# Graph attention layer with normalised inputs, per-destination edge softmax and residual

A Trainium2 kernel in Tile, and a series of changes to it. Each change is traced through the code, then its result is given.

The kernel normalises and rectifies node features, multiplies them by `wcat` on TensorE into a DRAM `table`, and then walks the edges in groups of 511, four groups to a quad and up to four quads to a super. For each quad GpSimd gathers source rows, VectorE builds one-hot matrices of the destinations, and TensorE forms logits in PSUM. `softmax` takes segment maxima by scans over a whole super, and `sums` then accumulates weighted rows per window of 96 destinations, with `pt`, or `acc` for the groups of the last two quads, carrying the open destination from one group to the next. Python generators interleaved by `together` and `next` fix the order in which instructions are written. The pools' slots and the tracked dependencies order the engines, while `checked` tests the layout assumptions and sets `flag`, which selects the slow path `tile_any_order`.

## The inputs

The reference program's inputs, by name, type and shape:

~~~text
x: float32 [12500, 128]
src: int32 [200000]
dst: int32 [200000]
edge_attr_64: float32 [200000, 64]
L0_gnn_W_node: float32 [128, 128]
L0_gnn_W_edge: float32 [128, 64]
L0_gnn_a: float32 [4, 96]
~~~

## The kernel

This version passes the check below.

~~~python
from contextlib import ExitStack
import concourse.bass as bass
import concourse.tile as tile
from concourse import mybir
from concourse.masks import make_identity
from concourse._compat import with_exitstack
F32 = mybir.dt.float32
BF16 = mybir.dt.bfloat16
I32 = mybir.dt.int32
AF = mybir.ActivationFunctionType
OP = mybir.AluOpType
AX = mybir.AxisListType
P = 128
H, HD = 4, 32
HW = HD + 1
D = H * HD
EPS = 1e-5
SLOPE = 0.2
LN2 = 0.6931471805599453
R_CNT, R_SRC, ROW = H * HW, H * HW + 1, H * HW + 5
J = 4
GE = J * P
NE = GE - 1
WIN = 96
QG = 4
SBG = 16
PIECES = 3
SIDE = PIECES * H
NODE_T = 9
RAW = 4
SETS = max(NODE_T, QG * J)
PAD = 1 << 20
def blocks(total, step):
    return [(i, min(step, total - i)) for i in range(0, total, step)]
@with_exitstack
def kernel_body(
    ctx: ExitStack,
    tc: tile.TileContext,
    x: bass.AP,
    src: bass.AP,
    src_by_edge: bass.AP,
    dst: bass.AP,
    dst_by_edge: bass.AP,
    dst_rows: bass.AP,
    dst_ends: bass.AP,
    edge_t: bass.AP,
    w_node: bass.AP,
    w_node_t: bass.AP,
    w_edge2: bass.AP,
    a_cols: bass.AP,
    out: bass.AP,
    N: int,
    E: int,
):
    nc = tc.nc
    NP = x.shape[0]
    G = dst_rows.shape[0]
    NT = NP // P
    assert NT * P == NP >= N + WIN and x.shape[1] == D == P
    consts = ctx.enter_context(tc.tile_pool(name="consts", bufs=1))
    dram = ctx.enter_context(tc.tile_pool(name="dram", bufs=1, space=bass.MemoryType.DRAM))
    table = dram.tile([NP, ROW], F32, name="table")
    side = dram.tile([NP, SIDE], BF16, name="side")
    ident = consts.tile([P, P], F32, name="ident")
    make_identity(nc, ident)
    eps = consts.tile([P, 1], F32, name="eps")
    nc.vector.memset(eps, EPS)
    part = consts.tile([P, 1], F32, name="part")
    nc.gpsimd.iota(part, pattern=[[0, 1]], base=0, channel_multiplier=1,
                   allow_small_or_imprecise_dtypes=True)
    lane = consts.tile([P, WIN], F32, name="lane")
    nc.gpsimd.iota(lane, pattern=[[1, WIN]], base=0, channel_multiplier=0,
                   allow_small_or_imprecise_dtypes=True)
    ones = consts.tile([P, P], F32, name="ones")
    nc.vector.memset(ones, 1.0)
    srci = consts.tile([P, G, J], I32, name="srci")
    slot = consts.tile([P, G, J], F32, name="slot")
    node_at = consts.tile([P, G], F32, name="node_at")
    is_last = consts.tile([P, G, J], BF16, name="is_last")
    base = consts.tile([1, G], I32, name="base")
    cont = consts.tile([1, G], F32, name="cont")
    thru = consts.tile([1, G], F32, name="thru")
    flag = consts.tile([1, 1], I32, name="flag")
    quads = blocks(G, QG)
    nq = len(quads)
    raw = RAW
    assert raw == 4 <= nq
    g_raw = sum(quads[raw - 1])
    gath = ctx.enter_context(tc.tile_pool(name="gath", bufs=8))
    GA = {}
    def gather(q, rows, width):
        g0, m = quads[q]
        ga = GA[q] = gath.tile([P, QG, J, ROW], F32, name="ga")
        for i in range(m):
            n = -(-min(E - (g0 + i) * NE + 1, GE) // P)
            if n < J:
                nc.vector.memset(ga[:, i, n:, :], 0.0)
            for j in range(n):
                nc.gpsimd.indirect_dma_start(
                    out=ga[:, i, j, 0:width], out_offset=None, in_=rows,
                    in_offset=bass.IndirectOffsetOnAxis(ap=srci[:, g0 + i, j:j + 1], axis=0))
    def together(*steps):
        steps = list(steps)
        while steps:
            steps = [st for st in steps if next(st, steps) is not steps]
    by_tile = lambda d, t0, T: d.rearrange("(p t) c -> p t c", p=P)[:, t0:t0 + T, :]
    with tc.manual_schedule():
        nc.sync.dma_start(srci[:, :g_raw], src_by_edge[:, :g_raw])
        for q in range(raw):
            gather(q, x, D)
        wcat = consts.tile([P, ROW], F32, name="wcat")
        heads_of = lambda t: t[:, 0:H * HW].rearrange("p (h w) -> p h w", w=HW)
        wblk = consts.tile([P, 2 * H], F32, name="wblk")
        with tc.tile_pool(name="prep", bufs=1) as prep, tc.tile_pool(
            name="prep_ps", bufs=1, space=bass.MemoryType.PSUM
        ) as prep_ps:
            wn = prep.tile([P, D], F32, name="wn")
            nc.scalar.dma_start(wn, w_node)
            we = prep.tile([P, P], F32, name="we")
            nc.scalar.dma_start(we, w_edge2)
            ab = prep.tile([P, 3, H], F32, name="ab")
            nc.scalar.dma_start(ab, a_cols)
            nc.vector.memset(wcat, 0.0)
            nc.scalar.dma_start(heads_of(wcat)[:, :, 0:HD],
                                w_node_t.rearrange("p (h d) -> p h d", d=HD))
            ws_ps = prep_ps.tile([P, 2, H], F32, name="ws_ps")
            nc.tensor.matmul(ws_ps, wn, ab[:, 0:2, :], start=True, stop=True)
            we_ps = prep_ps.tile([P, H], F32, name="we_ps")
            nc.tensor.matmul(we_ps, we, ab[:, 2, :], start=True, stop=True)
            nc.vector.tensor_copy(wcat[:, R_SRC:R_SRC + H], ws_ps[:, 0, :])
            nc.vector.tensor_copy(heads_of(wcat)[:, :, HD], ws_ps[:, 1, :])
            nc.vector.memset(wblk, 0.0)
            half = P // 2
            nc.vector.tensor_copy(wblk[0:half, 0:H], we_ps[0:half, :])
            nc.vector.tensor_copy(wblk[half:P, H:2 * H], we_ps[half:P, :])
        def statistics(pool, rows, T):
            assert nc.vector.BN_STATS_DIM == 6
            stats = pool.tile([P, SETS, 6], F32, name="stats")
            for t in range(T):
                nc.vector.bn_stats(stats[:, t, :], rows[:, t, :])
                if t % 3 == 2 or t == T - 1:
                    yield
            two = stats[:, :T, :].rearrange("p t (o k) -> p t o k", k=3)
            both = pool.tile([P, SETS, 2], F32, name="both")
            nc.vector.tensor_tensor(both[:, :T, :], two[:, :, 0, 1:3], two[:, :, 1, 1:3], op=OP.add)
            apart = pool.tile([P, SETS], F32, name="apart")
            nc.vector.tensor_tensor(apart[:, :T], two[:, :, 0, 1], two[:, :, 1, 1], op=OP.subtract)
            nc.vector.scalar_tensor_tensor(apart[:, :T], apart[:, :T], D / 4, apart[:, :T],
                                           op0=OP.mult, op1=OP.mult)
            nc.vector.tensor_tensor(apart[:, :T], apart[:, :T], both[:, :T, 1], op=OP.add)
            rstd = pool.tile([P, SETS], F32, name="rstd")
            nc.scalar.activation(rstd[:, :T], apart[:, :T], AF.Sqrt, bias=eps, scale=1 / D)
            nc.vector.reciprocal(rstd[:, :T], rstd[:, :T])
            shift = pool.tile([P, SETS], F32, name="shift")
            nc.vector.scalar_tensor_tensor(shift[:, :T], both[:, :T, 0], -0.5, rstd[:, :T],
                                           op0=OP.mult, op1=OP.mult)
            return rstd, shift
        def scaled(to, rows, T, rstd, shift):
            for t in range(T):
                nc.scalar.activation(to[:, t, :], rows[:, t, :], AF.Relu,
                                     bias=shift[:, t:t + 1], scale=rstd[:, t:t + 1])
                if t % 3 == 2 or t == T - 1:
                    yield
        RAWS = {}
        def gathered_inputs(q):
            return GA[q][:, :quads[q][1]].rearrange("p g j r -> p (g j) r")[:, :, 0:D]
        def raw_statistics(pool, q):
            RAWS[q] = yield from statistics(pool, gathered_inputs(q), quads[q][1] * J)
        def raw_scaled(q):
            rows = gathered_inputs(q)
            yield from scaled(rows, rows, quads[q][1] * J, *RAWS.pop(q))
        def several(n, *steps):
            k = 0
            for st in steps:
                for _ in st:
                    k += 1
                    if k % n == 0:
                        yield
        def converted(q, psum, turn_pool, copy):
            ga = GA[q]
            m = quads[q][1]
            made = []
            def turned_over(i):
                hT_ps = psum.tile([P, 512], F32, name="acc")
                hT_ps = hT_ps.rearrange("p (j e) -> p j e", j=J)
                for j in range(J):
                    nc.tensor.transpose(hT_ps[:, j, :], ga[:, i, j, 0:D], ident)
                hT = turn_pool.tile([P, J, P], F32, name="hT_e", bufs=2)
                copy(hT, hT_ps)
                made.append(hT)
            turned_over(0)
            for i in range(m):
                yield
                if i + 1 < m:
                    turned_over(i + 1)
                for k in range(J // 2):
                    row_ps = psum.tile([P, 512], F32, name="acc")
                    row_ps = row_ps.rearrange("p (j e) -> p j e", j=2)
                    for j in range(2):
                        nc.tensor.matmul(row_ps[:, j, :ROW], made[i][:, 2 * k + j, :],
                                         wcat, start=True, stop=True)
                    nc.scalar.copy(ga[:, i, 2 * k:2 * k + 2, :], row_ps[:, :, :ROW])
            rows = ga[:, :m].rearrange("p g j r -> p (g j) r")
            nc.scalar.copy(
                rows[:, :, 0:H * HW].rearrange("p t (h w) -> p t h w", w=HW)[:, :, :, HD],
                ones[:, 0:1].unsqueeze(2).to_broadcast([P, m * J, H]))
            nc.scalar.copy(rows[:, :, R_CNT], ones[:, 0:m * J])
            yield
        stay = ctx.enter_context(tc.tile_pool(name="stay", bufs=1))
        raw_pool = ctx.enter_context(tc.tile_pool(name="raw", bufs=2))
        load = ctx.enter_context(tc.tile_pool(name="load", bufs=3))
        EA, DB, PW = {}, {}, {}
        first = stay.tile([1, G], F32, name="first")
        last = stay.tile([1, G], F32, name="last")
        def fetch_edges(q):
            g0, m = quads[q]
            ea = EA[q] = load.tile([P, QG, 2, P], F32, name="ea")
            nc.sync.dma_start(ea[:, :m], edge_t[:, g0:g0 + m])
            db = DB[q] = load.tile([WIN, QG, GE], I32, name="db", bufs=2)
            nc.sync.dma_start(db[:, :m, :], dst.rearrange("(g e) -> g e", e=GE)[g0:g0 + m]
                              .unsqueeze(0).to_broadcast([WIN, m, GE]))
        with tc.tile_pool(name="node", bufs=2) as node, tc.tile_pool(
            name="node_ps", bufs=2, space=bass.MemoryType.PSUM
        ) as node_ps, tc.tile_pool(name="index", bufs=1) as index, tc.tile_pool(
            name="index_ps", bufs=1, space=bass.MemoryType.PSUM
        ) as index_ps:
            di = index.tile([P, G, J], I32, name="di")
            ends_i = index.tile([1, 2, G], I32, name="ends_i")
            nc.scalar.dma_start(ends_i, dst_ends)
            nc.scalar.dma_start(di, dst_by_edge)
            nc.scalar.dma_start(srci[:, g_raw:], src_by_edge[:, g_raw:])
            def indexed():
                own = index.tile([1, G], F32, name="own")
                nc.vector.tensor_copy(own, ends_i[:, 0, :])
                nc.vector.tensor_copy(last, ends_i[:, 1, :])
                nc.vector.tensor_copy(first, own)
                nc.vector.memset(first[:, 0:1], 0.0)
                yield
                nc.vector.tensor_copy(base, first)
                nc.vector.memset(cont[:, 0:1], 0.0)
                nc.vector.tensor_tensor(cont[:, 1:G], own[:, 1:G], last[:, 0:G - 1],
                                        op=OP.is_equal)
                yield
                nc.vector.tensor_tensor(thru, own, last, op=OP.is_equal)
                nc.vector.tensor_tensor(thru, thru, cont, op=OP.mult)
                wide_ps = []
                for k, of in enumerate((first, last)):
                    w = index_ps.tile([P, G], F32, name=f"wide{k}")
                    nc.tensor.matmul(w, ones[0:1, :], of, start=True, stop=True)
                    wide_ps.append(w)
                yield
                nc.vector.tensor_scalar(node_at, wide_ps[0], part, None, op0=OP.add)
                yield
                nc.vector.tensor_tensor(slot, di, wide_ps[0].unsqueeze(2).to_broadcast([P, G, J]),
                                        op=OP.subtract)
                yield
                nc.vector.tensor_tensor(is_last, di,
                                        wide_ps[1].unsqueeze(2).to_broadcast([P, G, J]),
                                        op=OP.is_equal)
                yield
                nc.vector.tensor_scalar(slot[0:1, :, 0], cont, -1.0, None, op0=OP.add)
                nc.vector.tensor_copy(is_last[0:1, :, 0], thru)
                yield
            ends = [3, 6]
            sizes = ends + [n for _, n in blocks(NT - 2 * sum(ends), NODE_T)] + ends[::-1]
            sets = [(sum(sizes[:k]), T) for k, T in enumerate(sizes)]
            assert NT > 2 * sum(ends)
            XT, HN, MV = {}, {}, {}
            tgt = node.tile([P, NT, H], F32, name="tgt", bufs=1)
            def load_nodes(b):
                if b < len(sets):
                    t0, T = sets[b]
                    XT[b] = node.tile([P, NODE_T, D], F32, name="xt", bufs=5)
                    nc.sync.dma_start(XT[b][:, :T, :], by_tile(x, t0, T))
            def node_statistics(b):
                if b < len(sets):
                    MV[b] = yield from statistics(node, XT[b], sets[b][1])
            def node_scaled(b):
                if b < len(sets):
                    HN[b] = node.tile([P, NODE_T, D], F32, name="hn", bufs=2)
                    yield from scaled(HN[b], XT.pop(b), sets[b][1], *MV.pop(b))
            waiting = []
            def turn_nodes(b, t1, m, row):
                hT_ps = node_ps.tile([P, 512], F32, name="hT_ps")
                hT_ps = hT_ps[:, 0:3 * P].rearrange("p (t e) -> p t e", e=P)
                for t in range(m):
                    nc.tensor.transpose(hT_ps[:, t, :], HN[b][:, t1 + t, :], ident)
                hT = node.tile([P, 3, P], F32, name="hT")
                nc.vector.tensor_copy(hT[:, :m, :], hT_ps[:, :m, :])
                waiting.append((b, t1, m, hT, row))
            def node_values():
                b, t1, m, hT, row = waiting.pop(0)
                row_ps = node_ps.tile([P, 512], F32, name="row_ps")
                row_ps = row_ps[:, 0:3 * 160].rearrange("p (t r) -> p t r", r=160)
                for t in range(m):
                    nc.tensor.matmul(row_ps[:, t, :ROW], hT[:, t, :], wcat, start=True, stop=True)
                nc.scalar.copy(row[:, t1:t1 + m, :], row_ps[:, :m, :ROW])
                t0, T = sets[b]
                if t1 + m < T:
                    return
                one = row[:, :T, 0:H * HW].rearrange("p t (h w) -> p t h w", w=HW)[:, :, :, HD]
                nc.vector.tensor_copy(tgt[:, t0:t0 + T, :], one)
                nc.vector.memset(one, 1.0)
                nc.vector.memset(row[:, :T, R_CNT:R_CNT + 1], 1.0)
                nc.sync.dma_start(by_tile(table, t0, T), row[:, :T, :])
            def pieces():
                tp = node.tile([P, NT, PIECES, H], BF16, name="tp", bufs=1)
                for k in range(PIECES):
                    nc.vector.tensor_copy(tp[:, :, k, :], tgt)
                    if k < PIECES - 1:
                        nc.vector.tensor_tensor(tgt, tgt, tp[:, :, k, :], op=OP.subtract)
                nc.sync.dma_start(side.rearrange("(p t) c -> p (t c)", p=P),
                                  tp.rearrange("p t k h -> p (t k h)"))
            for b in range(4):
                load_nodes(b)
            together(node_statistics(0))
            together(node_statistics(1), node_scaled(0))
            index_steps = indexed()
            norm_raw = several(1, raw_statistics(raw_pool, 0), raw_scaled(0))
            for b, (t0, T) in enumerate(sets):
                load_nodes(b + 4)
                if b >= len(sets) - 3 and b - len(sets) + 3 < min(2, nq):
                    fetch_edges(b - len(sets) + 3)
                row = node.tile([P, NODE_T, ROW], F32, name="row")
                later = node_statistics(b + 2)
                soon = node_scaled(b + 1)
                for t1, m in blocks(T, 3):
                    turn_nodes(b, t1, m, row)
                    if len(waiting) > 1:
                        node_values()
                    next(later, None)
                    next(soon, None)
                    if 4 <= b < 8:
                        next(index_steps, None)
                    if b >= len(sets) - 5:
                        next(norm_raw, None)
                together(later, soon)
            node_values()
            pieces()
            together(index_steps)
            together(norm_raw)
    per = SBG // QG
    ends = [2, 2], [3, 3, 2, 2, 2, 2]
    amid = max(nq - sum(ends[0]) - sum(ends[1]), 0)
    supers = []
    for m in ends[0] + [n for _, n in blocks(amid, per)] + ends[1]:
        q0 = sum(supers[-1]) if supers else 0
        supers += [(q0, min(m, nq - q0))] if q0 < nq else []
    of_quad = {q: s for s, (q0, m) in enumerate(supers) for q in range(q0, q0 + m)}
    assert sorted(of_quad) == list(range(nq))
    with tc.tile_pool(name="work", bufs=2) as work, \
            tc.tile_pool(name="turned", bufs=1) as turned, \
            tc.tile_pool(name="ps", bufs=1, space=bass.MemoryType.PSUM) as ps:
        XW, LG, AT, U, DR = {}, {}, {}, {}, {}
        const_ps = ps.tile([P, WIN + G + QG * H], F32, name="const_ps")
        lane_ps, node_ps = const_ps[:, 0:WIN], const_ps[:, WIN:WIN + G]
        share_ps = const_ps[0:WIN, WIN + G:].rearrange("p (g h) -> p g h", h=H)
        nc.vector.tensor_copy(lane_ps, lane)
        nc.vector.tensor_copy(node_ps, node_at)
        tops = consts.tile([1, H, len(supers) + 1], F32, name="tops")
        nc.vector.memset(tops, 0.0)
        def groups(s):
            q0, m = supers[s]
            g0 = quads[q0][0]
            return g0, quads[q0 + m - 1][0] + quads[q0 + m - 1][1] - g0
        def window(g):
            return nc.values_load(
                base[0:1, g:g + 1], engines=[mybir.EngineType.SP], min_val=0, max_val=N - 1,
                skip_runtime_bounds_check_because="a destination, which is a node")
        def fetch_windows(q):
            g0, m = quads[q]
            pw = PW[q] = load.tile([WIN, QG, SIDE], BF16, name="pw")
            xw = XW[q] = work.tile([WIN, QG, D], F32, name="xw", bufs=8)
            at = [window(g0 + i) for i in range(m)]
            for i in range(m):
                nc.sync.dma_start(pw[:, i, :], side[bass.ds(at[i], WIN), :])
            for i in range(m):
                nc.sync.dma_start(xw[:, i, :], x[bass.ds(at[i], WIN), :])
        def fetch(q):
            if q not in EA:
                fetch_edges(q)
            fetch_windows(q)
            if q not in GA:
                gather(q, table, ROW)
        def fetch_rows(s):
            g0, m = groups(s)
            dr = DR[s] = turned.tile([SBG * H, NE + 2], I32, name="dr", bufs=2)
            nc.sync.dma_start(dr[0:H * m, :],
                              dst_rows[g0:g0 + m, :].unsqueeze(0).to_broadcast([H, m, NE + 2]))
        def open_logits(q):
            if q == supers[of_quad[q]][0]:
                fetch_rows(of_quad[q])
            if q + 2 < nq:
                fetch(q + 2)
            AT[q] = work.tile([WIN, QG, GE], BF16, name="at")
            LG[q] = ps.tile([P, QG, J, PIECES, H], F32, name="lg")
        def logits(q, i):
            g0, m = quads[q]
            if i >= m:
                return
            ea, db, at, lg = EA[q], DB[q], AT[q], LG[q]
            sw = PW[q][:, i, :]
            nc.vector.tensor_tensor(
                at[:, i, :], node_ps[0:WIN, g0 + i:g0 + i + 1].to_broadcast([WIN, GE]), db[:, i, :],
                op=OP.is_equal)
            for w in range(2):
                for j in (2 * w, 2 * w + 1):
                    nc.tensor.matmul(lg[:, i, j].rearrange("p k h -> p (k h)"),
                                     at[:, i, j * P:(j + 1) * P], sw,
                                     start=i + j == 0, stop=False, skip_group_check=True)
                nc.tensor.matmul(lg[:, i, 2 * w:2 * w + 2, 0, :], ea[:, i, w, :], wblk,
                                 start=False, stop=True, skip_group_check=True)
        def add_sources(q):
            s = of_quad[q]
            g0, m = quads[q]
            s0, sm = groups(s)
            if s not in U:
                U[s] = turned.tile([P, J, SBG * H], F32, name="U", bufs=2)
            u = U[s][:, :, 0:sm * H].rearrange("p j (h g) -> p g j h", h=H)[:, g0 - s0:g0 - s0 + m]
            st = work.tile([P, QG, J, H], F32, name="st")
            nc.vector.tensor_reduce(st[:, :m], LG[q][:, :m].rearrange("p g j k h -> p g j h k"),
                                    AX.X, OP.add)
            nc.vector.tensor_tensor(u, st[:, :m], GA[q][:, :m, :, R_SRC:R_SRC + H], op=OP.add)
            for kept in (EA, DB, PW, AT, LG):
                del kept[q]
        class acc_pool:
            @staticmethod
            def tile(shape, dtype, name):
                return ps.tile(shape, dtype, name=name, bufs=3)
        XS = {}
        def softmax(s):
            g0, m = groups(s)
            u = U.pop(s)
            R = m * H
            dr = DR.pop(s)
            kp = turned.tile([SBG * H, GE + 1], F32, name="kp")
            nc.vector.tensor_tensor(kp[:R, 1:GE], dr[:R, 1:NE + 1], dr[:R, 0:NE], op=OP.is_equal)
            nc.vector.memset(kp[:R, GE:GE + 1], 0.0)
            same, same_next = kp[:R, 1:GE], kp[:R, 2:GE + 1]
            t_ps = ps.tile([SBG * H, GE], F32, name="t_ps")
            for j in range(J):
                nc.tensor.transpose(t_ps[:R, j * P:(j + 1) * P], u[:, j, :R], ident)
            low = turned.tile([P, NE], F32, name="low")
            nc.scalar.mul(low[:R], t_ps[:R, 1:GE], SLOPE)
            yield
            att = t_ps[:R, 1:GE]
            nc.vector.tensor_tensor(att, att, low[:R], op=OP.max)
            run = turned.tile([SBG * H, GE], F32, name="run")
            nc.vector.memset(run[:R, 0:1], 0.0)
            run_e = run[:R, 1:GE]
            nc.vector.tensor_tensor_scan(run_e, same, att, initial=0.0, op0=OP.mult, op1=OP.max)
            ex_ps = ps.tile([P, 2 * J * SBG * H], F32, name="ex_ps", bufs=2)
            other = ex_ps[:, J * SBG * H:]
            row_ps = other[0:1, 0:R]
            nc.tensor.matmul(row_ps, run[:R, GE - 1:GE], ident[:R, :R], start=True, stop=True)
            yield
            ends = turned.tile([1, H, SBG + 1], F32, name="ends")
            nc.vector.tensor_copy(ends[:, :, 0], tops[:, :, s])
            for h in range(H):
                nc.vector.tensor_tensor_scan(ends[:, h, 1:m + 1], thru[:, g0:g0 + m],
                                             row_ps[:, h * m:(h + 1) * m], initial=tops[:, h, s:s + 1],
                                             op0=OP.mult, op1=OP.max)
            nc.vector.tensor_copy(tops[:, :, s + 1], ends[:, :, m])
            into = turned.tile([1, SBG * H], F32, name="into")
            nc.vector.tensor_tensor(into[:, :R].rearrange("o (h g) -> o h g", h=H), ends[:, :, 0:m],
                                    cont[:, g0:g0 + m].unsqueeze(1).to_broadcast([1, H, m]), op=OP.mult)
            col_ps = other[0:R, 0:1]
            nc.tensor.matmul(col_ps, into[:, :R], ones[0:1, 0:1], start=True, stop=True)
            yield
            col = turned.tile([SBG * H, 1], F32, name="col")
            nc.vector.tensor_copy(col[:R], col_ps)
            nc.vector.tensor_tensor_scan(run_e, same, att, initial=col[:R], op0=OP.mult, op1=OP.max)
            top = turned.tile([SBG * H, NE], F32, name="top")
            half = NE // 2
            nc.vector.tensor_tensor_scan(top[:R, half:][:, ::-1], same_next[:, half:][:, ::-1],
                                         run_e[:, half:][:, ::-1], initial=0.0,
                                         op0=OP.mult, op1=OP.max)
            nc.vector.tensor_tensor_scan(top[:R, 0:half][:, ::-1], same_next[:, 0:half][:, ::-1],
                                         run_e[:, 0:half][:, ::-1], initial=top[:R, half:half + 1],
                                         op0=OP.mult, op1=OP.max)
            ex = turned.tile([SBG * H, GE], F32, name="ex")
            nc.vector.memset(ex[:R, 0:1], 0.0)
            nc.vector.tensor_tensor(ex[:R, 1:GE], att, top[:R], op=OP.subtract)
            nc.scalar.activation(ex[:R, 1:GE], ex[:R, 1:GE], AF.Exp)
            fac = turned.tile([SBG * H, 1], F32, name="fac")
            nc.scalar.activation(fac[:R], top[:R, 0:1], AF.Exp, bias=col[:R], scale=-1.0)
            nc.vector.scalar_tensor_tensor(run_e, same_next, 0.0, top[:R],
                                           op0=OP.is_equal, op1=OP.mult)
            diag = turned.tile([SBG * H, SBG * H], F32, name="diag")
            nc.vector.tensor_scalar(diag[:R, :R], ident[:R, :R], fac[:R], None, op0=OP.mult)
            yield
            for j in range(J):
                nc.tensor.transpose(ex_ps[:, j * SBG * H:j * SBG * H + R], ex[:R, j * P:(j + 1) * P],
                                    ident[:R, :R])
            other = acc_pool.tile([P, 512], F32, name="acc")
            fac_ps = other[:, 0:R]
            nc.tensor.matmul(fac_ps, ones[:R, :], diag[:R, :R], start=True, stop=True)
            facs = turned.tile([P, SBG * H], F32, name="facs", bufs=2)
            nc.scalar.copy(facs[:, :R], fac_ps)
            top_ps = other[:, 512 - J * SBG * H:].rearrange("p (j r) -> p j r", j=J)[:, :, 0:R]
            for j in range(J):
                nc.tensor.transpose(top_ps[:, j, :], run[:R, j * P:(j + 1) * P], ident[:R, :R])
            xs = turned.tile([P, J, SBG * H], F32, name="xs", bufs=2)
            nc.scalar.copy(xs[:, :, 0:R], top_ps)
            XS[s] = ex_ps[:, 0:J * SBG * H].rearrange("p (j r) -> p j r", j=J), xs, facs
            yield
        begun = []
        state = {}
        def complete():
            division = state.pop("division", None)
            if begun:
                complete_group(*begun.pop())
            if division:
                divide(*division)
        def complete_group(q, i, ga, hot, pt, acc, fc):
            g0, m = quads[q]
            g = g0 + i
            if g:
                before = state["before"]
                nc.vector.tensor_tensor(
                    ga[0:1, i, 0, 0:H * HW].rearrange("p (h w) -> p h w", w=HW),
                    before[WIN:WIN + 1, 0:H * HW].rearrange("p (h w) -> p h w", w=HW),
                    fc.unsqueeze(2).to_broadcast([1, H, HW]), op=OP.mult)
                nc.scalar.copy(ga[0:1, i, 0, R_CNT:R_CNT + 1], before[WIN:WIN + 1, R_CNT:R_CNT + 1])
            nc.tensor.matmul(acc, hot[:, i, 0, :], ga[:, i, 0, :], start=False, stop=True)
            nc.scalar.copy(pt[:, i, :], acc)
            state["before"] = acc if q >= nq - FREE else pt[:, i, :]
            if i == m - 1 or q == nq - 1:
                lo = i if q == nq - 1 else 0
                den = work.tile([WIN, QG, H], F32, name="den")
                nc.scalar.activation(den[:, lo:i + 1, :], pt[0:WIN, lo:i + 1, R_SRC:R_SRC + H],
                                     AF.Exp, scale=-1.0)
                state["division"] = q, pt, den, lo, i + 1
        FREE = 2
        HOT = {}
        def marks(q):
            g0, m = quads[q]
            hot = work.tile([P, QG, J, WIN + 1], F32, name="hot", bufs=3)
            nc.scalar.copy(hot[:, :m, :, WIN], is_last[:, g0:g0 + m, :])
            if q >= nq - FREE:
                for i in range(m):
                    for j in range(J):
                        nc.gpsimd.tensor_scalar(hot[:, i, j, 0:WIN], lane, slot[:, g0 + i, j:j + 1],
                                                None, op0=OP.is_equal)
            return hot
        def sums(q):
            g0, m = quads[q]
            s = of_quad[q]
            s0, sm = groups(s)
            ga = GA.pop(q)
            heads = lambda t: t[:, :, 0:sm * H].rearrange("p j (h g) -> p j h g", h=H)
            ex, xs, facs = XS[s]
            fc = facs[WIN:WIN + 1, 0:sm * H].rearrange("p (h g) -> p h g", h=H)
            pt = work.tile([WIN + 1, QG, ROW], F32, name="pt", bufs=3)
            hot = HOT.pop(q) if q in HOT else marks(q)
            for i in range(m):
                nc.scalar.copy(ga[:, i, :, R_SRC:R_SRC + H], heads(xs)[:, :, :, g0 - s0 + i])
            for i in range(m):
                g = g0 + i
                if q == nq - 1 - FREE and i == 1:
                    for k in range(FREE):
                        HOT[nq - FREE + k] = marks(nq - FREE + k)
                val = ga[:, i, :, 0:H * HW].rearrange("p j (h w) -> p j h w", w=HW)
                nc.vector.tensor_tensor(
                    val, val, heads(ex)[:, :, :, g - s0].unsqueeze(3).to_broadcast([P, J, H, HW]),
                    op=OP.mult)
                if q < nq - FREE:
                    nc.vector.tensor_tensor(
                        hot[:, i, :, 0:WIN], lane_ps.unsqueeze(1).to_broadcast([P, J, WIN]),
                        slot[:, g, :].unsqueeze(2).to_broadcast([P, J, WIN]), op=OP.is_equal)
                acc = ps.tile([P, 512], F32, name="acc", bufs=3)[0:WIN + 1, 0:ROW]
                for j in range(1, J):
                    nc.tensor.matmul(acc, hot[:, i, j, :], ga[:, i, j, :], start=j == 1, stop=False)
                complete()
                begun.append((q, i, ga, hot, pt, acc, fc[:, :, g - s0]))
                yield
        def divide(q, pt, den, lo, hi):
            n = hi - lo
            xw = XW[q][:, lo:hi]
            pt = pt[0:WIN, lo:hi]
            den = den[:, lo:hi]
            others = work.tile([WIN, QG], F32, name="others")
            nc.vector.tensor_scalar(others[:, :n], pt[:, :, R_CNT], -1.0, float(E),
                                    op0=OP.mult, op1=OP.add)
            nc.vector.tensor_tensor(den, den, others[:, :n].unsqueeze(2).to_broadcast([WIN, n, H]),
                                    op=OP.mult)
            val = pt[:, :, 0:H * HW].rearrange("p g (h w) -> p g h w", w=HW)
            nc.vector.tensor_tensor(den, den, val[:, :, :, HD], op=OP.add)
            nc.vector.reciprocal(share_ps[:, :n, :], den)
            res = work.tile([WIN, QG, D], F32, name="res")
            nc.vector.tensor_tensor(
                res[:, :n, :].rearrange("p g (h d) -> p g h d", d=HD), val[:, :, :, 0:HD],
                share_ps[:, :n, :].unsqueeze(3).to_broadcast([WIN, n, H, HD]), op=OP.mult)
            add = nc.gpsimd if nq - 1 > q >= nq - 1 - FREE else nc.vector
            add.tensor_tensor(res[:, :n, :], res[:, :n, :], xw, op=OP.add)
            for i in range(n):
                nc.sync.dma_start(out[bass.ds(window(quads[q][0] + lo + i), WIN), :], res[:, i, :])
        def all_logits(q):
            flush()
            open_logits(q)
            for i in range(QG):
                logits(q, i)
                yield
            state["logits"] = q
        def flush():
            if "logits" in state:
                add_sources(state.pop("logits"))
        def late(q, copy=nc.scalar.copy):
            return [converted(q, acc_pool, work, copy)]
        def normed(q):
            return several(2, raw_statistics(raw_pool, q), raw_scaled(q))
        def checked():
            bad = turned.tile([1, 2, G], F32, name="bad")
            nc.vector.tensor_tensor(bad[:, 0, :], last, first, op=OP.subtract)
            yield
            nc.vector.tensor_scalar(bad[:, 0, :], bad[:, 0, :], float(WIN - 1), None, op0=OP.is_gt)
            yield
            nc.vector.tensor_tensor(bad[:, 1, 1:G], first[:, 1:G], first[:, 0:G - 1],
                                    op=OP.subtract)
            yield
            nc.vector.tensor_scalar(bad[:, 1, 1:G], bad[:, 1, 1:G], float(WIN), None, op0=OP.is_gt)
            nc.vector.tensor_scalar(bad[:, 1, 0:1], first[:, G - 1:G], float(N - WIN), None,
                                    op0=OP.is_lt)
            yield
            fell = turned.tile([P, -(-G // P)], F32, name="fell")
            nc.vector.memset(fell, 0.0)
            for k, (g0, n) in enumerate(blocks(G, P)):
                rows = turned.tile([P, NE + 1], I32, name="rows")
                nc.scalar.dma_start(rows[:n], dst_rows[g0:g0 + n, 0:NE + 1])
                yield
                falls = turned.tile([P, NE], F32, name="low")
                nc.vector.tensor_tensor(falls[:n], rows[:n, 1:NE + 1], rows[:n, 0:NE], op=OP.is_lt)
                nc.vector.tensor_reduce(fell[:n, k:k + 1], falls[:n], AX.X, OP.max)
                yield
            fell_ps = acc_pool.tile([P, 512], F32, name="acc")[0:1, 0:fell.shape[1]]
            nc.tensor.matmul(fell_ps, ones[:, 0:1], fell, start=True, stop=True)
            worst = turned.tile([1, 3], F32, name="worst")
            nc.vector.tensor_reduce(worst[:, 1:2], fell_ps, AX.X, OP.max)
            yield
            nc.vector.tensor_reduce(worst[:, 0:1], bad.rearrange("o b g -> o (b g)"), AX.X, OP.max)
            yield
            nc.vector.tensor_tensor(worst[:, 2:3], worst[:, 0:1], worst[:, 1:2], op=OP.add)
            nc.vector.tensor_scalar(worst[:, 2:3], worst[:, 2:3], 0.5, None, op0=OP.is_gt)
            nc.vector.tensor_copy(flag, worst[:, 2:3])
            yield
        def softmax_next(s):
            flush()
            yield from softmax(s)
        with tc.manual_schedule():
            for q in range(min(2, nq)):
                fetch(q)
            on_vector = nc.vector.tensor_copy
            together(*late(0, on_vector), normed(1))
            together(*late(1, on_vector), all_logits(0), normed(2))
            for q in range(1, supers[0][1]):
                together(all_logits(q), raw_statistics(raw_pool, 3))
            check_steps = checked()
            for s, (q0, m) in enumerate(supers):
                ahead = list(range(q0 + m, sum(supers[s + 1]))) if s + 1 < len(supers) else []
                now, ahead = ahead[:1], ahead[1:]
                together(*([sums(q0 - 1)] if s else late(2) + [raw_scaled(3)]),
                         *map(all_logits, now), softmax_next(s))
                for k in range(m - 1):
                    now, ahead = ahead[:1], ahead[1:]
                    together(sums(q0 + k), *map(all_logits, now))
                    if s > 4:
                        next(check_steps, None)
                for a in ahead:
                    together(all_logits(a))
                if not s:
                    complete()
                    together(*late(3))
            flush()
            together(sums(nq - 1))
            complete()
            complete()
            together(check_steps)
            redo = nc.values_load(flag[0:1, 0:1], min_val=0, max_val=1)
    with tc.If(redo > 0):
        tile_any_order(tc, x, src, dst, edge_t, table, side, wblk, ident, part, out, by_tile, E)
@with_exitstack
def tile_any_order(ctx, tc, x, src, dst, edge_t, table, side, wblk, ident, part, out, by_tile, E):
    nc = tc.nc
    NP, EP = x.shape[0], src.shape[0]
    NT = NP // P
    pool = ctx.enter_context(tc.tile_pool(name="any", bufs=1))
    psum = ctx.enter_context(tc.tile_pool(name="any_ps", bufs=1, space=bass.MemoryType.PSUM))
    dram = ctx.enter_context(tc.tile_pool(name="any_dram", bufs=1, space=bass.MemoryType.DRAM))
    states = dram.tile([NP + P, ROW], F32, name="states")
    zero = pool.tile([P, 9, ROW], F32, name="zero")
    nc.vector.memset(zero, 0.0)
    for t0, T in blocks(NT, 9):
        nc.sync.dma_start(by_tile(states[0:NP], t0, T), zero[:, :T, :])
    nc.sync.dma_start(states[NP:NP + P, :], zero[:, 0, :])
    trash = pool.tile([P, 1], F32, name="trash")
    nc.vector.tensor_scalar(trash, part, float(NP), None, op0=OP.add)
    mid = pool.tile([P, 1], F32, name="mid")
    nc.vector.memset(mid, 63.0 * LN2)
    power = pool.tile([P, 1], F32, name="power")
    nc.scalar.activation(power, part, AF.Exp, bias=mid, scale=-LN2)
    bound = pool.tile([P, 1], F32, name="bound")
    nc.vector.tensor_scalar(bound, power, 2.5, None, op0=OP.mult)
    pairs = edge_t.rearrange("k g w p -> k (g w) p")
    src_c = src.rearrange("(c p o) -> c p o", p=P, o=1)
    dst_c = dst.rearrange("(c p o) -> c p o", p=P, o=1)
    with tc.For_i(0, EP // (2 * P), 1) as pair:
        eT = pool.tile([P, 1, P], F32, name="any_eT")
        nc.sync.dma_start(eT, pairs[:, bass.ds(pair, 1), :])
        lg = psum.tile([P, 2, H], F32, name="any_lg")
        nc.tensor.matmul(lg, eT[:, 0, :], wblk, start=True, stop=True)
        for c in range(2):
            si = pool.tile([P, 1], I32, name="any_si")
            di = pool.tile([P, 1], I32, name="any_di")
            nc.sync.dma_start(si, src_c[bass.ds(pair * 2 + c, 1)].rearrange("c p o -> (c p) o"))
            nc.sync.dma_start(di, dst_c[bass.ds(pair * 2 + c, 1)].rearrange("c p o -> (c p) o"))
            dfl = pool.tile([P, 1], F32, name="any_df")
            nc.vector.tensor_scalar(dfl, di, float(NP - 1), None, op0=OP.min)
            nc.vector.tensor_copy(di, dfl)
            ga = pool.tile([P, ROW], F32, name="any_ga")
            tg = pool.tile([P, SIDE], BF16, name="any_tg")
            st = pool.tile([P, ROW], F32, name="any_st")
            for o, i, ix in ((ga, table, si), (tg, side, di),
                             (st, states[0:NP], di)):
                nc.gpsimd.indirect_dma_start(
                    out=o, out_offset=None, in_=i,
                    in_offset=bass.IndirectOffsetOnAxis(ap=ix[:, 0:1], axis=0))
            dT = psum.tile([P, P], F32, name="any_dT")
            nc.tensor.transpose(dT, dfl.to_broadcast([P, P]), ident)
            same = pool.tile([P, P], F32, name="any_same")
            nc.vector.tensor_tensor(same, dT, dfl.to_broadcast([P, P]), op=OP.is_equal)
            att = pool.tile([P, H], F32, name="any_att")
            nc.vector.tensor_tensor(att, lg[:, c, :], ga[:, R_SRC:R_SRC + H], op=OP.add)
            for k in range(PIECES):
                nc.vector.tensor_tensor(att, att, tg[:, k * H:(k + 1) * H],
                                        op=OP.add)
            nc.vector.scalar_tensor_tensor(att, att, SLOPE, att, op0=OP.mult, op1=OP.max)
            aT = psum.tile([P, H, P], F32, name="any_aT")
            for h in range(H):
                nc.tensor.transpose(aT[:, h, :], att[:, h:h + 1].to_broadcast([P, P]), ident)
            masked = pool.tile([P, H, P], F32, name="any_masked")
            nc.vector.tensor_tensor(masked, aT, same.unsqueeze(1).to_broadcast([P, H, P]), op=OP.mult)
            top = pool.tile([P, H], F32, name="any_top")
            nc.vector.tensor_reduce(top, masked, AX.X, OP.max)
            old = st[:, R_SRC:R_SRC + H]
            nc.vector.tensor_tensor(top, top, old, op=OP.max)
            ex = pool.tile([P, 2, H], F32, name="any_ex")
            nc.vector.tensor_tensor(ex[:, 0, :], att, top, op=OP.subtract)
            nc.vector.tensor_tensor(ex[:, 1, :], old, top, op=OP.subtract)
            nc.scalar.activation(ex, ex, AF.Exp)
            val = ga[:, 0:H * HW].rearrange("p (h w) -> p h w", w=HW)
            nc.vector.tensor_tensor(val, val, ex[:, 0, :].unsqueeze(2).to_broadcast([P, H, HW]),
                                    op=OP.mult)
            nc.vector.tensor_copy(ga[:, R_SRC:R_SRC + 1], power)
            sums = psum.tile([P, ROW], F32, name="any_sums")
            nc.tensor.matmul(sums[:, 0:R_SRC + 1], same, ga[:, 0:R_SRC + 1], start=True, stop=True)
            acc = st[:, 0:H * HW].rearrange("p (h w) -> p h w", w=HW)
            nc.vector.tensor_tensor(acc, acc, ex[:, 1, :].unsqueeze(2).to_broadcast([P, H, HW]),
                                    op=OP.mult)
            nc.vector.tensor_tensor(st[:, 0:R_SRC], st[:, 0:R_SRC], sums[:, 0:R_SRC], op=OP.add)
            nc.vector.tensor_copy(old, top)
            late = pool.tile([P, 2], F32, name="any_late")
            nc.vector.tensor_tensor(late[:, 0:1], dfl, trash, op=OP.subtract)
            nc.vector.scalar_tensor_tensor(late[:, 1:2], sums[:, R_SRC:R_SRC + 1], bound,
                                           late[:, 0:1], op0=OP.is_lt, op1=OP.mult)
            ati = pool.tile([P, 1], I32, name="any_ati")
            nc.vector.tensor_tensor(ati, late[:, 1:2], trash, op=OP.add)
            nc.gpsimd.indirect_dma_start(
                out=states, out_offset=bass.IndirectOffsetOnAxis(ap=ati[:, 0:1], axis=0),
                in_=st, in_offset=None)
    for t0, T in blocks(NT, 9):
        tab = pool.tile([P, 9, ROW], F32, name="any_tab")
        nc.sync.dma_start(tab[:, :T, :], by_tile(states[0:NP], t0, T))
        xt = pool.tile([P, 9, D], F32, name="any_xt")
        nc.sync.dma_start(xt[:, :T, :], by_tile(x, t0, T))
        others = pool.tile([P, 9], F32, name="any_others")
        nc.vector.tensor_scalar(others[:, :T], tab[:, :T, R_CNT], -1.0, float(E),
                                op0=OP.mult, op1=OP.add)
        den = pool.tile([P, 9, H], F32, name="any_den")
        nc.scalar.activation(den[:, :T, :], tab[:, :T, R_SRC:R_SRC + H], AF.Exp, scale=-1.0)
        nc.vector.tensor_tensor(den[:, :T, :], den[:, :T, :],
                                others[:, :T].unsqueeze(2).to_broadcast([P, T, H]), op=OP.mult)
        val = tab[:, :T, 0:H * HW].rearrange("p t (h w) -> p t h w", w=HW)
        nc.vector.tensor_tensor(den[:, :T, :], den[:, :T, :], val[:, :, :, HD], op=OP.add)
        nc.vector.reciprocal(den[:, :T, :], den[:, :T, :])
        res = pool.tile([P, 9, D], F32, name="any_res")
        nc.vector.tensor_tensor(
            res[:, :T, :].rearrange("p t (h d) -> p t h d", d=HD), val[:, :, :, 0:HD],
            den[:, :T, :].unsqueeze(3).to_broadcast([P, T, H, HD]), op=OP.mult)
        nc.vector.tensor_tensor(res[:, :T, :], res[:, :T, :], xt[:, :T, :], op=OP.add)
        nc.sync.dma_start(by_tile(out, t0, T), res[:, :T, :])
_INS = ['x', 'src', 'dst', 'edge_attr_64', 'L0_gnn_W_node', 'L0_gnn_W_edge', 'L0_gnn_a']
def laid_out(x, src, dst, edge, w_node, w_edge, a):
    import numpy as np
    N, E = x.shape[0], src.shape[0]
    G = -(-E // NE)
    NP = -(-(N + WIN) // P) * P
    fill = G * NE - E
    def grouped(v, pad):
        v = np.concatenate([v, np.full((fill, *v.shape[1:]), pad, v.dtype)])
        v = v.reshape(G, NE, *v.shape[1:])
        return np.concatenate([np.full((G, 1, *v.shape[2:]), pad, v.dtype), v], 1)
    by_edge = lambda v: np.ascontiguousarray(v.reshape(G, J, P).transpose(2, 0, 1))
    minus = np.full(1, -1, dst.dtype)
    places = grouped(dst, PAD)
    before = np.concatenate([minus, places[:-1, -1]])
    after = np.concatenate([places[1:, 1], minus])
    ends = np.stack([places[:, 1], np.concatenate([places[:-1, -1], dst[-1:]])])
    sources = grouped(src, 0)
    et = grouped(edge, 0).reshape(G, 2, 2, P, edge.shape[1]).transpose(2, 4, 0, 1, 3)
    et = et.reshape(P, G, 2, P)
    cols = np.zeros((D, 3, H), a.dtype)
    for h in range(H):
        cols[h * HD:(h + 1) * HD, :, h] = a[h].reshape(3, HD).T
    return {
        "x": np.concatenate([x, np.zeros((NP - N, D), x.dtype)]),
        "src": sources.reshape(-1),
        "src_by_edge": by_edge(sources),
        "dst": places.reshape(-1),
        "dst_by_edge": by_edge(places),
        "dst_rows": np.concatenate([before[:, None], places[:, 1:], after[:, None]], 1),
        "dst_ends": ends[None],
        "edge_t": et,
        "w_node": w_node,
        "w_node_t": w_node.T,
        "w_edge2": np.concatenate([w_edge, w_edge], 1),
        "a_cols": cols,
    }
def kernel(**inputs):
    import numpy as _np
    import concourse.bacc as _bacc
    import concourse.tile as _tile
    from concourse import mybir as _mybir
    from concourse.bass_utils import run_bass_kernel_spmd as _run
    nc = _bacc.Bacc("TRN2", target_bir_lowering=False, num_devices=1)
    arrays, args = {}, []
    for name, v in laid_out(*[_np.asarray(inputs[n]) for n in _INS]).items():
        v = _np.ascontiguousarray(v)
        arrays[f"in_{name}_dram"] = v
        args.append(nc.dram_tensor(f"in_{name}_dram", v.shape, _mybir.dt.from_np(v.dtype), kind="ExternalInput").ap())
    N, E = inputs["x"].shape[0], inputs["src"].shape[0]
    args.append(nc.dram_tensor("out_0_dram", arrays["in_x_dram"].shape, _mybir.dt.float32, kind="ExternalOutput").ap())
    with _tile.TileContext(nc) as tc:
        kernel_body(tc, *args, N, E)
    r = _run(nc, [arrays], core_ids=[0])
    return r.results[0]["out_0_dram"][:N]
~~~

## The check

Each version is built for the chip and then run in the instruction-level simulator with its race detector on. The run must end, and the outputs must be finite and agree with the reference within bounds. A version can fail by a data race (a PSUM bank conflict among them), a semaphore race, a deadlock, NaN or inf, wrong values, a read of memory that it has not written, or a refusal by the build. The simulator fills memory that was never written with NaN and refuses most reads of bytes that still belong to an earlier tile. Tile gives a tile its slot at its first write; tiles of one tag take their slots in the order in which the code first writes them, while other ready work may be reordered; a deadlock over slots is found when the kernel is built.

## Change 1, to the kernel above

~~~diff
--- before.py
+++ after.py
@@ -552,7 +552,8 @@
             ex, xs, facs = XS[s]
             fc = facs[WIN:WIN + 1, 0:sm * H].rearrange("p (h g) -> p h g", h=H)
             pt = work.tile([WIN + 1, QG, ROW], F32, name="pt", bufs=3)
-            hot = HOT.pop(q) if q in HOT else marks(q)
+            hot = work.tile([P, QG, J, WIN + 1], F32, name="hot")
+            nc.scalar.copy(hot[:, :m, :, WIN], is_last[:, g0:g0 + m, :])
             for i in range(m):
                 nc.scalar.copy(ga[:, i, :, R_SRC:R_SRC + H], heads(xs)[:, :, :, g0 - s0 + i])
             for i in range(m):
~~~

The change makes `sums` request a fresh `hot` for every quad and copy `is_last` into its last column, in place of taking the tile from `HOT` or `marks`. Two things are to be checked: whether columns `0:WIN` of `hot` are written for every quad before the matmuls read them, and whether the requests for `hot` in `sums` and `marks` can share the tag's slots.

In `sums`, `hot[:, i, :, 0:WIN]` is written only under `if q < nq - FREE:`. For quads `nq - 2` and `nq - 1`, `marks` compares into tiles of its own, and `sums` stores them in `HOT`, which no line reads any more. The fresh `hot` of those quads receives column `WIN` alone, so the matmuls on `hot[:, i, j, :]` would read 96 columns that nothing wrote. That is a fault, but one of the run.

`sums` requests `name="hot"` from `work` without `bufs`, so it takes the pool's `bufs=2`. `marks` requests the same name from the same pool with `bufs=3`. A tag shares one set of slots, and its count cannot be both 2 and 3. `sums(0)` makes the first request, with two. Quad `nq - 3` has four groups, so `sums(nq - 3)` reaches `i == 1` and calls `marks(nq - 2)`, which asks for three. The build refuses that request while the Python body is still being traced, before any unwritten column can be read.

Verdict: the build refuses it.

Result: the version was refused by the build.

~~~text
AssertionError: In a pool, same tags must have the same bufs, align_bytes and offset, but bufs 3 != 2 or align_bytes 32 != 32 or offset None != None for hot
  line 662, in kernel_body: together(*([sums(q0 - 1)] if s else late(2) + [raw_scaled(3)]),
  line 105, in together: steps = [st for st in steps if next(st, steps) is not steps]
  line 563, in sums: HOT[nq - FREE + k] = marks(nq - FREE + k)
  line 538, in marks: hot = work.tile([P, QG, J, WIN + 1], F32, name="hot", bufs=3)
~~~

## Change 2, to the kernel above

~~~diff
--- before.py
+++ after.py
@@ -539,9 +539,9 @@
             nc.scalar.copy(hot[:, :m, :, WIN], is_last[:, g0:g0 + m, :])
             if q >= nq - FREE:
                 for i in range(m):
-                    for j in range(J):
-                        nc.gpsimd.tensor_scalar(hot[:, i, j, 0:WIN], lane, slot[:, g0 + i, j:j + 1],
-                                                None, op0=OP.is_equal)
+                    nc.gpsimd.tensor_tensor(
+                        hot[:, i, :, 0:WIN], lane.unsqueeze(1).to_broadcast([P, J, WIN]),
+                        slot[:, g0 + i, :].unsqueeze(2).to_broadcast([P, J, WIN]), op=OP.is_equal)
             return hot
         def sums(q):
             g0, m = quads[q]
~~~

The change replaces the `J` `nc.gpsimd.tensor_scalar` comparisons per group in `marks` with one `nc.gpsimd.tensor_tensor` over broadcast views of `lane` and `slot`. Two things are to be checked: whether the broadcast views pair each element of `hot[:, i, :, 0:WIN]` with the same lane and slot as before, and whether every operand lies in memory that GpSimd can access.

`lane.unsqueeze(1).to_broadcast([P, J, WIN])` gives element (p, j, w) the value `lane[p, w]`, and the view of `slot` gives it `slot[p, g0 + i, j]`. Each removed call compared `lane` with the scalar `slot[:, g0 + i, j:j + 1]` into `hot[:, i, j, 0:WIN]`. The 4 · 96 pairs per partition are the same.

`hot` comes from `work`, `lane` and `slot` from `consts`, all in SBUF. The Trainium skill, under "GPSIMD Engine Reference", gives GpSimd no access to PSUM. The PSUM copy `lane_ps` is not named here, so every operand is reachable.

What decides is the operation. All three operands are `F32` and the operator is `OP.is_equal`. With a floating-point result, GpSimd's two-tensor form performs only addition, subtraction, multiplication and power. A comparison has no path there; the other such call, in `divide`, uses `OP.add`. `sums(nq - 3)` at `i == 1` calls `marks(nq - 2)`, where `q >= nq - FREE` holds, and the build refuses the instruction.

Verdict: the build refuses it.

Result: the version was refused by the build.

~~~text
AssertionError: tensor_tensor on nc.gpsimd: is_equal with in0 dt.float32, in1 dt.float32 and out dt.float32 has no Pool-engine datapath: with a floating-point out the Pool engine runs only pow, or add, subtract and mult on floating-point inputs (neuron-cc: NCC_IBIR766 "the Pool engine only supports pow/add/subtract/mult for float TensorTensor", or NCC_IXCG966 / NCC_IXCG083 when in0 is a 32- or 64-bit integer); use nc.vector.tensor_tensor
  line 661, in kernel_body: together(*([sums(q0 - 1)] if s else late(2) + [raw_scaled(3)]),
  line 105, in together: steps = [st for st in steps if next(st, steps) is not steps]
  line 562, in sums: HOT[nq - FREE + k] = marks(nq - FREE + k)
  line 542, in marks: nc.gpsimd.tensor_tensor(
~~~

## Change 3, to the kernel above

~~~diff
--- before.py
+++ after.py
@@ -440,7 +440,7 @@
             t_ps = ps.tile([SBG * H, GE], F32, name="t_ps")
             for j in range(J):
                 nc.tensor.transpose(t_ps[:R, j * P:(j + 1) * P], u[:, j, :R], ident)
-            low = turned.tile([P, NE], F32, name="low")
+            low = turned.tile([SBG * H, NE], F32, name="low")
             nc.scalar.mul(low[:R], t_ps[:R, 1:GE], SLOPE)
             yield
             att = t_ps[:R, 1:GE]
@@ -524,7 +524,7 @@
                 nc.scalar.copy(ga[0:1, i, 0, R_CNT:R_CNT + 1], before[WIN:WIN + 1, R_CNT:R_CNT + 1])
             nc.tensor.matmul(acc, hot[:, i, 0, :], ga[:, i, 0, :], start=False, stop=True)
             nc.scalar.copy(pt[:, i, :], acc)
-            state["before"] = acc if q >= nq - FREE else pt[:, i, :]
+            state["before"] = pt[:, i, :]
             if i == m - 1 or q == nq - 1:
                 lo = i if q == nq - 1 else 0
                 den = work.tile([WIN, QG, H], F32, name="den")
@@ -539,9 +539,9 @@
             nc.scalar.copy(hot[:, :m, :, WIN], is_last[:, g0:g0 + m, :])
             if q >= nq - FREE:
                 for i in range(m):
-                    for j in range(J):
-                        nc.gpsimd.tensor_scalar(hot[:, i, j, 0:WIN], lane, slot[:, g0 + i, j:j + 1],
-                                                None, op0=OP.is_equal)
+                    nc.gpsimd.tensor_tensor(
+                        hot[:, i, :, 0:WIN], lane.unsqueeze(1).to_broadcast([P, J, WIN]),
+                        slot[:, g0 + i, :].unsqueeze(2).to_broadcast([P, J, WIN]), op=OP.is_equal)
             return hot
         def sums(q):
             g0, m = quads[q]
@@ -552,22 +552,19 @@
             ex, xs, facs = XS[s]
             fc = facs[WIN:WIN + 1, 0:sm * H].rearrange("p (h g) -> p h g", h=H)
             pt = work.tile([WIN + 1, QG, ROW], F32, name="pt", bufs=3)
-            hot = HOT.pop(q) if q in HOT else marks(q)
+            hot = work.tile([P, QG, J, WIN + 1], F32, name="hot")
+            nc.scalar.copy(hot[:, :m, :, WIN], is_last[:, g0:g0 + m, :])
             for i in range(m):
                 nc.scalar.copy(ga[:, i, :, R_SRC:R_SRC + H], heads(xs)[:, :, :, g0 - s0 + i])
             for i in range(m):
                 g = g0 + i
-                if q == nq - 1 - FREE and i == 1:
-                    for k in range(FREE):
-                        HOT[nq - FREE + k] = marks(nq - FREE + k)
                 val = ga[:, i, :, 0:H * HW].rearrange("p j (h w) -> p j h w", w=HW)
                 nc.vector.tensor_tensor(
                     val, val, heads(ex)[:, :, :, g - s0].unsqueeze(3).to_broadcast([P, J, H, HW]),
                     op=OP.mult)
-                if q < nq - FREE:
-                    nc.vector.tensor_tensor(
-                        hot[:, i, :, 0:WIN], lane_ps.unsqueeze(1).to_broadcast([P, J, WIN]),
-                        slot[:, g, :].unsqueeze(2).to_broadcast([P, J, WIN]), op=OP.is_equal)
+                nc.vector.tensor_tensor(
+                    hot[:, i, :, 0:WIN], lane_ps.unsqueeze(1).to_broadcast([P, J, WIN]),
+                    slot[:, g, :].unsqueeze(2).to_broadcast([P, J, WIN]), op=OP.is_equal)
                 acc = ps.tile([P, 512], F32, name="acc", bufs=3)[0:WIN + 1, 0:ROW]
                 for j in range(1, J):
                     nc.tensor.matmul(acc, hot[:, i, j, :], ga[:, i, j, :], start=j == 1, stop=False)
@@ -591,8 +588,7 @@
             nc.vector.tensor_tensor(
                 res[:, :n, :].rearrange("p g (h d) -> p g h d", d=HD), val[:, :, :, 0:HD],
                 share_ps[:, :n, :].unsqueeze(3).to_broadcast([WIN, n, H, HD]), op=OP.mult)
-            add = nc.gpsimd if nq - 1 > q >= nq - 1 - FREE else nc.vector
-            add.tensor_tensor(res[:, :n, :], res[:, :n, :], xw, op=OP.add)
+            nc.vector.tensor_tensor(res[:, :n, :], res[:, :n, :], xw, op=OP.add)
             for i in range(n):
                 nc.sync.dma_start(out[bass.ds(window(quads[q][0] + lo + i), WIN), :], res[:, i, :])
         def all_logits(q):
@@ -627,9 +623,10 @@
             for k, (g0, n) in enumerate(blocks(G, P)):
                 rows = turned.tile([P, NE + 1], I32, name="rows")
                 nc.scalar.dma_start(rows[:n], dst_rows[g0:g0 + n, 0:NE + 1])
-                yield
-                falls = turned.tile([P, NE], F32, name="low")
+                falls = turned.tile([P, NE], F32, name="falls")
+                yield
                 nc.vector.tensor_tensor(falls[:n], rows[:n, 1:NE + 1], rows[:n, 0:NE], op=OP.is_lt)
+                yield
                 nc.vector.tensor_reduce(fell[:n, k:k + 1], falls[:n], AX.X, OP.max)
                 yield
             fell_ps = acc_pool.tile([P, 512], F32, name="acc")[0:1, 0:fell.shape[1]]
~~~

The change builds every `hot` in `sums`, carries `before` through `pt`, adds `xw` on VectorE, narrows `low`, and gives `falls` its own tag and another yield. Two things are to be checked: whether the `turned` and `work` pools fit in SBUF with the `falls` slot, and whether `before` names a written, still-held row of `pt` whenever `complete_group` reads it.

`hot` takes 4 · 4 · 97 · 4 = 6208 bytes per partition. `sums` requests it without `bufs`, so `work` keeps two slots where the kernel had three. `falls` adds 511 · 4 = 2044 bytes, padded to 2048, to `turned`; `low` costs the same per partition at 64 partitions as at 128. The total drops by 4160 bytes from one that fits. Two `hot` slots suffice: the last reader of quad q's tile is written before `sums(q + 2)` writes its own. `marks` still names `bufs=3`, but nothing calls it.

`nc.scalar.copy(pt[:, i, :], acc)` writes all 97 partitions just before `state["before"] = pt[:, i, :]`, and the next `complete_group` reads partition `WIN`. Across a quad edge, the one after quad 0 apart, it reads the old `pt`, then writes the new one, and `divide` on the old one follows in the same `complete()`. Two tiles are live in three slots, and `divide` only reads `pt`.

`falls` has its own slot, so `softmax` never waits on it across the added yield.

Verdict: it passes the check.

Result: the version passed the check.

## Change 4, on top of change 3

~~~diff
--- before.py
+++ after.py
@@ -531,18 +531,6 @@
                 nc.scalar.activation(den[:, lo:i + 1, :], pt[0:WIN, lo:i + 1, R_SRC:R_SRC + H],
                                      AF.Exp, scale=-1.0)
                 state["division"] = q, pt, den, lo, i + 1
-        FREE = 2
-        HOT = {}
-        def marks(q):
-            g0, m = quads[q]
-            hot = work.tile([P, QG, J, WIN + 1], F32, name="hot", bufs=3)
-            nc.scalar.copy(hot[:, :m, :, WIN], is_last[:, g0:g0 + m, :])
-            if q >= nq - FREE:
-                for i in range(m):
-                    nc.gpsimd.tensor_tensor(
-                        hot[:, i, :, 0:WIN], lane.unsqueeze(1).to_broadcast([P, J, WIN]),
-                        slot[:, g0 + i, :].unsqueeze(2).to_broadcast([P, J, WIN]), op=OP.is_equal)
-            return hot
         def sums(q):
             g0, m = quads[q]
             s = of_quad[q]
@@ -623,10 +611,9 @@
             for k, (g0, n) in enumerate(blocks(G, P)):
                 rows = turned.tile([P, NE + 1], I32, name="rows")
                 nc.scalar.dma_start(rows[:n], dst_rows[g0:g0 + n, 0:NE + 1])
-                falls = turned.tile([P, NE], F32, name="falls")
-                yield
+                yield
+                falls = turned.tile([P, NE], F32, name="low")
                 nc.vector.tensor_tensor(falls[:n], rows[:n, 1:NE + 1], rows[:n, 0:NE], op=OP.is_lt)
-                yield
                 nc.vector.tensor_reduce(fell[:n, k:k + 1], falls[:n], AX.X, OP.max)
                 yield
             fell_ps = acc_pool.tile([P, 512], F32, name="acc")[0:1, 0:fell.shape[1]]
~~~

The change deletes `FREE`, `HOT` and `marks`, returns `falls` to the tag `low`, and runs its comparison and reduction without a yield between them. Two things are to be checked: whether the shared `low` slot covers the partitions of `falls` and passes between `checked` and `softmax` in written order, and whether no remaining code refers to a deleted name.

`falls` is `[P, NE]` and `low` in `softmax` is `[SBG * H, NE]`; both take 511 · 4 = 2044 bytes per partition. A tag's slot has the size of its largest tile and is reserved on all 128 partitions, so `falls[:n]` with `n` up to 128 is covered. In `checked` the comparison and the reduction stand in one segment, so no other `low` is written between them. In `softmax` the `nc.scalar.mul` and the `OP.max` that reads `low[:R]` lie one yield apart, but one `together` drives `softmax_next(s)` to its end, and `next(check_steps, None)` is called only after that. Each holder's last read is therefore written before the next holder's first write.

In the version it starts from, `sums` requests `hot` itself and compares on VectorE for every quad. `complete_group` sets `state["before"] = pt[:, i, :]`, and `divide` adds with `nc.vector.tensor_tensor`. None of these names `FREE`, `HOT` or `marks`, and `marks` had no caller, so its deletion removes no instruction.

Verdict: it passes the check.

Result: the version passed the check.

## Change 5, to the kernel above

~~~diff
--- before.py
+++ after.py
@@ -440,7 +440,7 @@
             t_ps = ps.tile([SBG * H, GE], F32, name="t_ps")
             for j in range(J):
                 nc.tensor.transpose(t_ps[:R, j * P:(j + 1) * P], u[:, j, :R], ident)
-            low = turned.tile([P, NE], F32, name="low")
+            low = turned.tile([SBG * H, NE], F32, name="low")
             nc.scalar.mul(low[:R], t_ps[:R, 1:GE], SLOPE)
             yield
             att = t_ps[:R, 1:GE]
@@ -552,7 +552,8 @@
             ex, xs, facs = XS[s]
             fc = facs[WIN:WIN + 1, 0:sm * H].rearrange("p (h g) -> p h g", h=H)
             pt = work.tile([WIN + 1, QG, ROW], F32, name="pt", bufs=3)
-            hot = HOT.pop(q) if q in HOT else marks(q)
+            hot = work.tile([P, QG, J, WIN + 1], F32, name="hot")
+            nc.scalar.copy(hot[:, :m, :, WIN], is_last[:, g0:g0 + m, :])
             for i in range(m):
                 nc.scalar.copy(ga[:, i, :, R_SRC:R_SRC + H], heads(xs)[:, :, :, g0 - s0 + i])
             for i in range(m):
@@ -627,9 +628,10 @@
             for k, (g0, n) in enumerate(blocks(G, P)):
                 rows = turned.tile([P, NE + 1], I32, name="rows")
                 nc.scalar.dma_start(rows[:n], dst_rows[g0:g0 + n, 0:NE + 1])
-                yield
                 falls = turned.tile([P, NE], F32, name="low")
+                yield
                 nc.vector.tensor_tensor(falls[:n], rows[:n, 1:NE + 1], rows[:n, 0:NE], op=OP.is_lt)
+                yield
                 nc.vector.tensor_reduce(fell[:n, k:k + 1], falls[:n], AX.X, OP.max)
                 yield
             fell_ps = acc_pool.tile([P, 512], F32, name="acc")[0:1, 0:fell.shape[1]]
~~~

The change narrows `low` in `softmax` to `SBG * H` partitions, requests a fresh `hot` in `sums`, and adds a yield between writing and reducing `falls`. Two things are to be checked: whether columns `0:WIN` of each `hot` are written before its matmuls for the last `FREE` quads, and whether the `low` slot passes between `falls` and `softmax` without a circular wait.

Columns `0:WIN` of the fresh `hot` are written only under `if q < nq - FREE:`. For quads `nq - 2` and `nq - 1`, `marks` fills other tiles, left in `HOT`, so the matmuls would read 96 unwritten columns. That fault belongs to the run.

`falls` takes the single `low` slot at its comparison and frees it after the reduction, one yield later. With four quads in each of supers 5 and 6, the comparison ends super 6 and `softmax_next(7)` is written before the reduction. Its `nc.scalar.mul` waits for the slot, VectorE's `OP.max` waits for that product, and the reduction is written behind the `OP.max`. This circle belongs to scheduling, done on leaving the `TileContext`.

Tracing breaks before either. `sums` requests `hot` without `bufs`, so `work` gives 2; `marks` requests the same tag with `bufs=3`. `sums(0)` asks first, and `sums(nq - 3)` at `i == 1` calls `marks(nq - 2)`. One tag has one slot count, so the build refuses that second request.

Verdict: the build refuses it.

Result: the version was refused by the build.

~~~text
AssertionError: In a pool, same tags must have the same bufs, align_bytes and offset, but bufs 3 != 2 or align_bytes 32 != 32 or offset None != None for hot
  line 663, in kernel_body: together(*([sums(q0 - 1)] if s else late(2) + [raw_scaled(3)]),
  line 105, in together: steps = [st for st in steps if next(st, steps) is not steps]
  line 563, in sums: HOT[nq - FREE + k] = marks(nq - FREE + k)
  line 538, in marks: hot = work.tile([P, QG, J, WIN + 1], F32, name="hot", bufs=3)
~~~
